# A change to a kernel

A Trainium2 kernel in Tile for eight cores. Each change is traced through the code before it is run; then its result is given, and at the end why.

## The inputs

From the reference program:

~~~python
kernel_name = 'mk_seq_preln_d1_jaxref_r2_288565'
~~~

The reference program's inputs, by name, type and shape, before any split over the cores:

~~~text
L0_attn_x: bfloat16 [4, 2048, 512]
L0_attn_ln_g: bfloat16 [512]
L0_attn_ln_b: bfloat16 [512]
L0_attn_W_qkv: bfloat16 [512, 1536]
L0_attn_b_qkv: bfloat16 [1536]
L0_attn_W_gate: bfloat16 [512, 512]
L0_attn_b_gate: bfloat16 [512]
L0_attn_W_proj: bfloat16 [512, 512]
L0_attn_b_proj: bfloat16 [512]
L0_ffn_U1: bfloat16 [512, 128]
L0_ffn_V1: bfloat16 [128, 2048]
L0_ffn_b1: bfloat16 [2048]
L0_ffn_U2: bfloat16 [2048, 128]
L0_ffn_V2: bfloat16 [128, 512]
L0_ffn_b2: bfloat16 [512]
~~~

## The kernel

This version passes the check below.

~~~python
from contextlib import ExitStack
from concourse import bass, mybir
from concourse.libnrt import (
    PhysicalAddress,
    get_dma_mask_from_physical,
    logical_to_physical_core_id,
)
from concourse.masks import make_identity
ACT = mybir.ActivationFunctionType
ALU = mybir.AluOpType
BF = mybir.dt.bfloat16
F32 = mybir.dt.float32
EPS = 1e-5
P = 128
D = 512
KT = 4
TOK = 1024
NCH = TOK // P
HB = NCH // 2
NH = 16
DFF = 2048
FT = DFF // P
def input_shard_spec():
    return {"L0_attn_x": (("core_a", "core_b"), None, None)}
def _route(arm, rank):
    base = arm.logical - arm.logical % 8
    src = arm.pa.phys
    dst = logical_to_physical_core_id(base + rank, arm.node_id_4, trn_type="TRN2")
    pa = PhysicalAddress.from_phys(dst)
    return pa.pnc, pa.rid, get_dma_mask_from_physical(src, dst)
def _bits(x):
    return bin(x).count("1")
def kernel(tc, ins, outs):
    nc = tc.nc
    x = ins["L0_attn_x"].rearrange("b t d -> (b t) d")
    out = outs[0].rearrange("b t d -> (b t) d")
    MACS = ((0,), (1, 2), (3, 4), (5, 6), (7,))
    NM = len(MACS)
    with ExitStack() as es:
        cst = es.enter_context(tc.sbuf_pool(name="cst", bufs=1))
        wrk = es.enter_context(tc.sbuf_pool(name="wrk", bufs=2))
        psO = es.enter_context(tc.psum_pool(name="psO", bufs=1))
        pss = es.enter_context(tc.psum_pool(name="pss", bufs=2))
        psn = es.enter_context(tc.psum_pool(name="psn", bufs=3))
        psq = es.enter_context(tc.psum_pool(name="psq", bufs=1))
        kin = [cst.tile([P, 132], F32, name=f"kin{i}") for i in range(2)]
        recv = [cst.tile([P, 7, D], BF, name=f"recv{c}") for c in range(NCH)]
        cc = es.enter_context(
            tc.collective(
                replica_groups=[list(range(8))],
                shared_outs=[k[:] for k in kin] + [r[:] for r in recv],
                sems=2 + NCH,
            )
        )
        pid = nc.vector.partition_id()
        tbl = cst.tile([P, 8], F32, name="tbl")
        nc.gpsimd.memset(tbl[:], 0.0)
        nc.gpsimd.memset(tbl[:].rearrange("p (a b) -> p a b", b=2)[:, :, 1:2], 1.0)
        sel = cst.tile([P, 1], F32, name="sel")
        nc.vector.tensor_copy(sel[:], tbl[:, bass.ds(pid, 1)])
        es.enter_context(tc.manual_schedule())
        xts = [cst.tile([P, HB, D], BF, name=f"xt{i}", tag=f"X{i}") for i in range(2)]
        xv = x.rearrange("(w h c p) d -> w h p c d", w=2, h=2, p=P)
        for arm in tc.SwitchCoreId([mybir.EngineType.SP], n=256):
            half = arm.logical % 2
            for c in range(0, NCH, 2):
                j = c % HB
                nc.sync.dma_start(out=xts[c // HB][:, j : j + 2, :], in_=xv[c // HB, half][:, j : j + 2, :])
        def xtc(c):
            return xts[c // HB][:, c % HB, :]
        def load_rows(name, names):
            total = sum(ins[nm].shape[0] // P for nm in names)
            t = cst.tile([total, P], BF, name=name)
            r0 = 0
            for nm in names:
                n = ins[nm].shape[0] // P
                nc.scalar.dma_start(out=t[r0 : r0 + n, :], in_=ins[nm].rearrange("(n p) -> n p", p=P))
                r0 += n
            return t
        rows_a = load_rows("rows_a", ("L0_attn_ln_g", "L0_attn_ln_b", "L0_attn_b_gate"))
        rows_b = load_rows("rows_b", ("L0_attn_b_qkv", "L0_ffn_b1"))
        b1r = load_rows("b1r", ("L0_ffn_b1",))
        lg_c, lb_c, bg_c, bq_c, bk_c, b1_c = 0, 4, 8, 12, 16, 24
        wqkv = ins["L0_attn_W_qkv"].rearrange("(k p) n -> p k n", p=P)
        def wload(name, src, eng, n=D, k=KT, tag=None):
            t = cst.tile([P, k, n], BF, name=name, tag=tag or name)
            eng.dma_start(out=t[:], in_=src)
            return t
        def bcast(name, src, eng):
            t = cst.tile([P, D], BF, name=name)
            eng.dma_start(out=t[:], in_=src.partition_broadcast(P))
            return t
        wg = wload("wg", ins["L0_attn_W_gate"].rearrange("(k p) n -> p k n", p=P), nc.sync)
        wk = wload("wk", wqkv[:, :, D : 2 * D], nc.sync)
        bproj = bcast("bproj", ins["L0_attn_b_proj"][:], nc.sync)
        wv = wload("wv", wqkv[:, :, 2 * D : 3 * D], nc.sync)
        bv = bcast("bv", ins["L0_attn_b_qkv"][2 * D : 3 * D], nc.sync)
        wq = wload("wq", wqkv[:, :, 0:D], nc.sync)
        u1 = wload("u1", ins["L0_ffn_U1"].rearrange("(k p) n -> p k n", p=P), nc.sync, n=P)
        v1 = cst.tile([P, DFF], BF, name="v1")
        nc.sync.dma_start(out=v1[:], in_=ins["L0_ffn_V1"][:])
        u2 = wload("u2", ins["L0_ffn_U2"].rearrange("(k p) n -> p k n", p=P), nc.sync, n=P, k=FT)
        v2 = cst.tile([P, D], BF, name="v2")
        nc.sync.dma_start(out=v2[:], in_=ins["L0_ffn_V2"][:])
        b2 = bcast("b2", ins["L0_ffn_b2"][:], nc.sync)
        ones = cst.tile([P, P], BF, name="ones")
        nc.gpsimd.memset(ones[:], 1.0)
        wps = psO.tile([P, 4, P], F32, name="wps", tag="O")
        for _ in range(14):
            nc.tensor.matmul(
                wps[:], lhsT=ones[:], rhs=ones[:].unsqueeze(1).to_broadcast([P, 4, P]), start=True, stop=True,
            )
        ident = cst.tile([P, P], BF, name="ident")
        make_identity(nc, ident[:])
        mhalf = cst.tile([P, 16], F32, name="mhalf")
        nc.gpsimd.memset(mhalf[:], -0.5)
        warm = cst.tile([P, 2], BF, name="warm")
        nc.scalar.activation(warm[:, 0:1], ones[:, 0:1], ACT.Sigmoid)
        bias = cst.tile([P, 40], F32, name="bias")
        def bias_T(rows, c0, n):
            bps = psn.tile([P, 512], BF, name="bps", tag="n")
            nc.tensor.transpose(bps[:, 0:n], rows[:], ident[0:n, 0:n])
            nc.scalar.copy(bias[:, c0 : c0 + n], bps[:, 0:n])
        y1 = cst.tile([P, NCH, D], BF, name="y1")
        idr = cst.tile([P, NCH, P], BF, name="idr")
        mv = cst.tile([P, NCH, 2], F32, name="mv")
        y1T = [cst.tile([P, KT, HB * P], BF, name=f"y1T{i}", tag="B") for i in range(2)]
        y2T = [cst.tile([P, KT, HB * P], BF, name=f"y2T{i}", tag="C") for i in range(2)]
        lns = {}
        def ln_stats(c0, nb):
            cs = slice(c0, c0 + nb)
            sts = []
            for c in range(c0, c0 + nb):
                st = wrk.tile([P, 6], F32, name="st", tag="st", bufs=4)
                nc.vector.bn_stats(st[:], xtc(c))
                sts.append(st)
            for j, st in enumerate(sts):
                nc.vector.bn_aggr(mv[:, c0 + j, :], st[:])
            arg = wrk.tile([P, 2, nb], F32, name="arg", tag="arg", bufs=4)
            pw = wrk.tile([P, 2, nb], F32, name="pw", tag="pw", bufs=4)
            var = mv[:, cs, 1]
            nc.vector.tensor_scalar(arg[:, 0, :], var, EPS, None, op0=ALU.add)
            nc.vector.scalar_tensor_tensor(arg[:, 1, :], arg[:, 0, :], EPS, var, op0=ALU.mult, op1=ALU.add)
            nc.gpsimd.tensor_tensor(
                pw[:].rearrange("p a b -> p (a b)"), arg[:].rearrange("p a b -> p (a b)"),
                mhalf[:, 0 : 2 * nb], op=ALU.pow,
            )
            lns[c0] = (arg, pw)
        def ln_apply(c0, nb):
            arg, pw = lns[c0]
            for j in range(nb):
                c = c0 + j
                nc.vector.tensor_scalar(
                    y1[:, c, :], xtc(c), mv[:, c, 0:1], pw[:, 0, j : j + 1],
                    op0=ALU.subtract, op1=ALU.mult,
                )
        def ln_diag(c0, nb):
            arg, pw = lns[c0]
            r2 = wrk.tile([P, nb], F32, name="r2", tag="r2")
            nc.vector.tensor_tensor(r2[:], pw[:, 0, :], arg[:, 0, :], op=ALU.mult)
            nc.vector.tensor_tensor(r2[:], r2[:], pw[:, 1, :], op=ALU.mult)
            for j in range(nb):
                nc.vector.tensor_scalar(idr[:, c0 + j, :], ident[:], r2[:, j : j + 1], None, op0=ALU.mult)
        def ln_T1(h, kt):
            t1 = pss.tile([P, 512], F32, name="t1", tag="s")
            for j in range(HB):
                c = h * HB + j
                nc.tensor.matmul(
                    t1[:, j * P : (j + 1) * P], lhsT=y1[:, c, kt * P : (kt + 1) * P], rhs=ident[:],
                    start=True, stop=True,
                )
            if h and kt % 2 == 0:
                nc.vector.tensor_copy(y1T[h][:, kt, :], t1[:])
            else:
                nc.scalar.copy(y1T[h][:, kt, :], t1[:])
        def ln_T2(h, kt):
            t2 = psn.tile([P, 512], F32, name="t2", tag="n")
            for j in range(HB):
                c = h * HB + j
                nc.tensor.matmul(
                    t2[:, j * P : (j + 1) * P], lhsT=y1[:, c, kt * P : (kt + 1) * P], rhs=idr[:, c, :],
                    start=True, stop=True,
                )
            g_ap = bias[:, lg_c + kt : lg_c + kt + 1]
            b_ap = bias[:, lb_c + kt : lb_c + kt + 1]
            if kt % 2 == 0:
                nc.vector.tensor_scalar(y2T[h][:, kt, :], t2[:], g_ap, b_ap, op0=ALU.mult, op1=ALU.add)
            else:
                nc.scalar.activation(y2T[h][:, kt, :], t2[:], ACT.Identity, scale=g_ap, bias=b_ap)
        gate = [cst.tile([P, KT, HB * P], BF, name=f"gate{i}") for i in range(2)]
        NW = 2
        W = TOK // NW
        NCW = W // P
        rec = cst.tile([P, NCH], F32, name="rec")
        rr = cst.tile([P, TOK], BF, name="rr")
        drec = [cst.tile([P, HB, P], BF, name=f"drec{i}", tag="drec") for i in range(2)]
        def proj_T(w, m, wi, src):
            ps = psn.tile([P, W], F32, name="pj", tag="n")
            for kt in range(KT):
                nc.tensor.matmul(
                    ps[:], lhsT=w[:, kt, m * P : (m + 1) * P], rhs=src[wi][:, kt, :],
                    start=(kt == 0), stop=(kt == KT - 1),
                )
            return ps
        def gate_m(wi, m):
            ps = proj_T(wg, m, wi, y1T)
            nc.scalar.activation(
                gate[wi][:, m, :], ps[:], ACT.Sigmoid,
                bias=bias[:, bg_c + m : bg_c + m + 1],
            )
        def gate_mean(wi):
            mps = psq.tile([P, 512], F32, name="mps", tag="Q")
            for j in range(NCW):
                c = wi * NCW + j
                for kt in range(KT):
                    nc.tensor.matmul(
                        mps[:, j : j + 1], lhsT=gate[wi][:, kt, j * P : (j + 1) * P], rhs=ones[:, 0:1],
                        start=(j == 0 and kt == 0), stop=(j == NCW - 1 and kt == KT - 1), skip_group_check=True,
                    )
            cw = slice(wi * NCW, (wi + 1) * NCW)
            gm = wrk.tile([P, NCW], F32, name="gm", tag="gm")
            nc.vector.tensor_scalar(gm[:], mps[:, 0:NCW], 1.0 / D, EPS, op0=ALU.mult, op1=ALU.add)
            nc.vector.reciprocal(rec[:, cw], gm[:])
            for j in range(NCW):
                c = wi * NCW + j
                nc.vector.tensor_scalar(drec[wi][:, j, :], ident[:], rec[:, c : c + 1], None, op0=ALU.mult)
        def gate_rec(wi):
            rps = psq.tile([P, 512], F32, name="rps", tag="Q")
            for j in range(NCW):
                c = wi * NCW + j
                nc.tensor.matmul(rps[:, j * P : (j + 1) * P], lhsT=ones[:], rhs=drec[wi][:, j, :], start=True, stop=True)
            nc.vector.tensor_copy(rr[:, wi * W : (wi + 1) * W], rps[:])
        def gate_norm(wi, m):
            sl = gate[wi][:, m, :]
            nc.vector.tensor_tensor(sl, sl, rr[:, wi * W : (wi + 1) * W], op=ALU.mult)
        kT = [cst.tile([P, KT, HB * P], BF, name=f"kT{i}") for i in range(2)]
        qT = [cst.tile([P, KT, HB * P], BF, name=f"qT{i}", tag=("q0", "X0")[i]) for i in range(2)]
        def qk_mm(w, bcol, m, wi):
            ps = proj_T(w, m, wi, y2T)
            u = wrk.tile([P, W], BF, name="u", tag="u", bufs=5)
            nc.scalar.activation(u[:], ps[:], ACT.Relu, bias=bias[:, bcol + m : bcol + m + 1])
            return u
        def qk_gate(u, m, wi):
            nc.vector.tensor_tensor(u[:], u[:], gate[wi][:, m, :], op=ALU.mult)
        def qk_sq(u, dst, m, wi):
            nc.scalar.activation(u[:], u[:], ACT.Square)
            nc.gpsimd.tensor_scalar(dst[wi][:, m, :], u[:], 1.0, EPS, op0=ALU.mult, op1=ALU.add)
        va = cst.tile([P, NCH, NH, 33], BF, name="va")
        ktok = {}
        kvs = cst.tile([P, NCH, 4, 33], F32, name="kvs")
        def v_tok(c):
            ps = psn.tile([P, 512], F32, name="vps", tag="n")
            for kt in range(KT):
                nc.tensor.matmul(
                    ps[:], lhsT=y2T[c // HB][:, kt, (c % HB) * P : (c % HB + 1) * P], rhs=wv[:, kt, :],
                    start=(kt == 0), stop=(kt == KT - 1),
                )
            nc.vector.tensor_tensor(
                va[:, c, :, 0:32], ps[:].rearrange("p (h e) -> p h e", e=32),
                bv[:].rearrange("p (h e) -> p h e", e=32), op=ALU.add,
            )
        def k_tr(c):
            kps = pss.tile([P, 512], BF, name="kps", tag="s") if c < HB else psn.tile([P, 512], BF, name="kps", tag="n")
            tl = slice((c % HB) * P, (c % HB + 1) * P)
            for g in range(4):
                nc.tensor.transpose(kps[:, g * P : (g + 1) * P], kT[c // HB][:, g, tl], ident[:])
            ktok[c] = wrk.tile([P, D], BF, name="ktok", tag="ktok")
            nc.scalar.copy(ktok[c][:], kps[:])
        def kv_mm(c):
            kv = psq.tile([P, 4, 33], F32, name="kv", tag="Q")
            for g in range(4):
                for i in range(4):
                    h = 4 * g + i
                    nc.tensor.matmul(
                        kv[32 * i : 32 * i + 32, g, :], lhsT=ktok[c][:, h * 32 : h * 32 + 32], rhs=va[:, c, h, :],
                        start=(g == 0), stop=(g == 3), skip_group_check=True,
                    )
            if c % HB == 0:
                nc.vector.tensor_copy(kvs[:, c], kv[:])
            else:
                nc.vector.tensor_tensor(kvs[:, c], kvs[:, c - 1], kv[:], op=ALU.add)
        xb = cst.tile([P, NCH, D], F32, name="xb")
        x1 = xb
        def add_bproj(c):
            nc.gpsimd.tensor_tensor(xb[:, c, :], xtc(c), bproj[:], op=ALU.add)
        us = {}
        def kproj(wi, m):
            us[m] = qk_mm(wk, bk_c, m, wi)
        def kfin(wi, m):
            gate_norm(wi, m)
            qk_gate(us[m], m, wi)
        def ksq(wi, m):
            qk_sq(us[m], kT, m, wi)
        uq = {}
        def qproj(wi, m):
            uq[m] = qk_mm(wq, bq_c, m, wi)
        def qfin(wi, m):
            qk_gate(uq[m], m, wi)
        def qsq(wi, m):
            qk_sq(uq[m], qT, m, wi)
        ln_stats(0, 2)
        ln_stats(2, 2)
        ln_apply(0, 2)
        ln_apply(2, 2)
        bias_T(rows_a, 0, 12)
        for kt in range(KT):
            ln_T1(0, kt)
        nc.gpsimd.memset(va[:, :, :, 32:33], 1.0)
        mask = cst.tile([P, P], BF, name="mask")
        nc.gpsimd.memset(mask[:], 1.0)
        nc.gpsimd.affine_select(
            out=mask[:], in_=mask[:], pattern=[[1, P]], compare_op=ALU.is_ge, fill=0.0,
            base=0, channel_multiplier=-1,
        )
        ln_diag(0, 2)
        ln_diag(2, 2)
        ln_stats(4, 2)
        ln_stats(6, 2)
        for c in range(4):
            add_bproj(c)
        ln_diag(4, 2)
        ln_diag(6, 2)
        for m in range(KT):
            gate_m(0, m)
        bias_T(rows_b, 12, 28)
        for kt in range(KT):
            ln_T2(0, kt)
        gate_mean(0)
        kproj(0, 0)
        kproj(0, 1)
        gate_rec(0)
        kproj(0, 2)
        kproj(0, 3)
        v_tok(0)
        kfin(0, 0)
        v_tok(1)
        kfin(0, 1)
        ksq(0, 0)
        v_tok(2)
        kfin(0, 2)
        ksq(0, 1)
        v_tok(3)
        kfin(0, 3)
        ksq(0, 2)
        ln_apply(4, 2)
        qproj(0, 0)
        ksq(0, 3)
        ln_apply(6, 2)
        qproj(0, 1)
        qfin(0, 0)
        qproj(0, 2)
        k_tr(0)
        ln_T1(1, 0)
        kv_mm(0)
        k_tr(1)
        qfin(0, 1)
        qproj(0, 3)
        qsq(0, 0)
        kv_mm(1)
        k_tr(2)
        qfin(0, 2)
        ln_T1(1, 1)
        qsq(0, 1)
        kv_mm(2)
        k_tr(3)
        qfin(0, 3)
        ln_T1(1, 2)
        ln_T1(1, 3)
        qsq(0, 2)
        kv_mm(3)
        def exchange(i):
            src = kvs[:, (i + 1) * HB - 1].rearrange("p a b -> p (a b)")
            for arm in tc.SwitchCoreId([mybir.EngineType.Pool], n=256):
                rank = arm.logical % 8
                dst, rid, msk = _route(arm, rank ^ 1)
                cc.remote_dma(kin[i][:], src, remote_sem=cc.sems[i], pid=dst, routing_id=rid, dma_engine_mask=msk)
                peer = logical_to_physical_core_id(
                    arm.logical - rank + (rank ^ 1), arm.node_id_4, trn_type="TRN2"
                )
                cc.wait_inc(cc.sems[i], _bits(get_dma_mask_from_physical(peer, arm.pa.phys)), acquire=[kin[i][:]])
        sinit = [cst.tile([P, 4, 33], F32, name=f"sinit{i}") for i in range(2)]
        stt = cst.tile([P, NCH, 4, 33], BF, name="stt")
        def carry(i):
            kv = kin[i][:].rearrange("p (a b) -> p a b", b=33)
            if i == 0:
                nc.vector.tensor_scalar(sinit[0][:], kv, sel[:, 0:1], None, op0=ALU.mult)
                nc.vector.tensor_copy(stt[:, 0], sinit[0][:])
                nc.vector.tensor_tensor(sinit[1][:], kvs[:, HB - 1], kv, op=ALU.add)
            else:
                nc.vector.scalar_tensor_tensor(
                    sinit[1][:], kv, sel[:, 0:1], sinit[1][:], op0=ALU.mult, op1=ALU.add
                )
                nc.vector.tensor_copy(stt[:, HB], sinit[1][:])
        def state(c):
            if c < NCH and c % HB:
                nc.gpsimd.tensor_tensor(stt[:, c], kvs[:, c - 1], sinit[c // HB][:], op=ALU.add)
        exchange(0)
        gate_m(1, 0)
        qsq(0, 3)
        gate_m(1, 1)
        gate_m(1, 2)
        NS = 2 * NCH
        scs = {}
        os_ = {}
        def scores(s):
            c, ip = divmod(s, 2)
            w = c // HB
            tsl = slice((c % HB) * P, (c % HB + 1) * P)
            sps = [pss.tile([P, 4, P], F32, name="sp", tag="s") for _ in range(2)]
            for g in range(4):
                for par in range(2):
                    i = 2 * ip + par
                    rs = slice(32 * i, 32 * i + 32)
                    nc.tensor.matmul(sps[par][:, g, :], lhsT=kT[w][rs, g, tsl], rhs=qT[w][rs, g, tsl], start=True, stop=True)
            sc = [wrk.tile([P, 4, P], BF, name="sc", tag="sc", bufs=6) for _ in range(2)]
            nc.vector.tensor_tensor(
                sc[0][:], sps[0][:], mask[:].unsqueeze(1).to_broadcast([P, 4, P]), op=ALU.mult
            )
            nc.scalar.copy(sc[1][:], sps[1][:])
            nc.gpsimd.affine_select(
                out=sc[1][:], in_=sc[1][:], pattern=[[0, 4], [1, P]], compare_op=ALU.is_ge,
                fill=0.0, base=0, channel_multiplier=-1,
            )
            scs[s] = sc
        def attend(s):
            c, ip = divmod(s, 2)
            w = c // HB
            tsl = slice((c % HB) * P, (c % HB + 1) * P)
            if ip == 0:
                os_[c] = wrk.tile([P, D], BF, name="o", tag="o")
            ov = os_[c][:].rearrange("p (g i d) -> p i g d", i=4, d=32)
            O = psO.tile([P, 2, 512], F32, name="O", tag="O")
            sc = scs.pop(s)
            for g in range(4):
                for par in range(2):
                    i = 2 * ip + par
                    rs = slice(32 * i, 32 * i + 32)
                    nc.tensor.matmul(
                        O[:, par, g * 33 : (g + 1) * 33], lhsT=qT[w][rs, g, tsl], rhs=stt[rs, c, g, :],
                        start=(g == 0), stop=False, skip_group_check=True,
                    )
            for par in range(2):
                i = 2 * ip + par
                for g in range(4):
                    nc.tensor.matmul(
                        O[:, par, g * 33 : (g + 1) * 33], lhsT=sc[par][:, g, :], rhs=va[:, c, 4 * g + i, :],
                        start=False, stop=(g == 3), skip_group_check=True,
                    )
            Ov = O[:, :, 0:132].rearrange("p a (g e) -> p a g e", e=33)
            den = wrk.tile([P, 2, 4], F32, name="den", tag="den")
            nc.vector.tensor_scalar(den[:], Ov[:, :, :, 32], EPS, None, op0=ALU.add)
            nc.vector.reciprocal(den[:], den[:])
            nc.vector.tensor_tensor(
                ov[:, 2 * ip : 2 * ip + 2], Ov[:, :, :, 0:32],
                den[:].unsqueeze(3).to_broadcast([P, 2, 4, 32]), op=ALU.mult,
            )
        oTs = {}
        ys = {}
        yTs = {}
        mac_of = {c: (m, j) for m, cs in enumerate(MACS) for j, c in enumerate(cs)}
        def transpose4(dst, src, eng):
            ps = psn.tile([P, 512], BF, name="tr", tag="n")
            for g in range(4):
                nc.tensor.transpose(ps[:, g * P : (g + 1) * P], src[:, g * P : (g + 1) * P], ident[:])
            pv = ps[:].rearrange("p (g t) -> p g t", g=4)
            if eng is nc.scalar:
                nc.scalar.copy(dst, pv)
            else:
                eng.tensor_copy(dst, pv)
        def o_tr(c):
            oTs[c] = wrk.tile([P, KT, P], BF, name="oT", tag="oT")
            transpose4(oTs[c][:], os_.pop(c), nc.vector if c >= NCH - 2 else nc.scalar)
        def o_proj(c):
            oT = oTs.pop(c)
            pp = psn.tile([P, 512], F32, name="pp", tag="n")
            for kt in range(KT):
                nc.tensor.matmul(
                    pp[:], lhsT=oT[:, kt, :], rhs=wp[:, kt, :], start=(kt == 0), stop=(kt == KT - 1),
                )
            nc.vector.tensor_tensor(x1[:, c, :], pp[:], xb[:, c, :], op=ALU.add)
        def o_stats(c):
            st = wrk.tile([P, 6], F32, name="st2", tag="st", bufs=4)
            mv2 = wrk.tile([P, 2], F32, name="mv2", tag="mv2")
            ve = wrk.tile([P, 1], F32, name="ve", tag="ve")
            nc.vector.bn_stats(st[:], x1[:, c, :])
            ys[c] = (st, mv2, ve)
        def o_rstd(c):
            st, mv2, ve = ys[c]
            nc.vector.bn_aggr(mv2[:], st[:])
            nc.vector.tensor_scalar(ve[:], mv2[:, 1:2], EPS, None, op0=ALU.add)
            nc.gpsimd.tensor_tensor(ve[:], ve[:], mhalf[:, 0:1], op=ALU.pow)
        def y_fin(c):
            st, mv2, ve = ys[c]
            y = wrk.tile([P, D], BF, name="y", tag="y")
            nc.vector.tensor_scalar(y[:], x1[:, c, :], mv2[:, 0:1], ve[:, 0:1], op0=ALU.subtract, op1=ALU.mult)
            nc.gpsimd.tensor_tensor(x1[:, c, :], x1[:, c, :], b2[:], op=ALU.add)
            ys[c] = y
        def y_tr(c):
            m, j = mac_of[c]
            if j == 0:
                yTs[m] = wrk.tile([P, KT, len(MACS[m]) * P], BF, name="yT", tag="yT")
            transpose4(yTs[m][:, :, j * P : (j + 1) * P], ys.pop(c), nc.vector if c >= NCH - 2 else nc.scalar)
        def ffn(mac):
            chunks = MACS[mac]
            mt = len(chunks) * P
            nf = 512 // mt
            env = {}
            tail = mac >= NM - 2
            def cp(dst, src):
                if tail:
                    nc.vector.tensor_copy(dst, src)
                else:
                    nc.scalar.copy(dst, src)
            def first():
                Pp = psn.tile([P, 512], F32, name="Pp", tag="n")
                yT = yTs.pop(mac)
                for kt in range(KT):
                    nc.tensor.matmul(
                        Pp[:, 0:mt], lhsT=u1[:, kt, :], rhs=yT[:, kt, :], start=(kt == 0), stop=(kt == KT - 1)
                    )
                env["PT"] = wrk.tile([P, mt], BF, name="PT", tag="PT")
                cp(env["PT"][:], Pp[:, 0:mt])
                env["H"] = {}
            def q_acc(f0):
                if f0 == 0:
                    env["Q"] = psq.tile([P, 512], F32, name="Qp", tag="Q")
                for f in range(f0, f0 + nf):
                    nc.tensor.matmul(
                        env["Q"][:, 0:mt], lhsT=u2[:, f, :], rhs=env["H"][f0][:, f - f0, :],
                        start=(f == 0), stop=(f == FT - 1),
                    )
            def pair(f0):
                def go():
                    hp = psn.tile([P, nf, mt], F32, name="hp", tag="n")
                    H = env["H"][f0] = wrk.tile([P, nf, mt], BF, name="H", tag="H", bufs=5)
                    in_mm = tail and (f0 // nf) % 2 == 1
                    if in_mm:
                        nc.tensor.matmul(
                            hp[:], lhsT=b1r[:], rhs=ident[0:FT, f0 : f0 + nf].unsqueeze(2).to_broadcast([FT, nf, mt]),
                            start=True, stop=False, skip_group_check=True,
                        )
                    for j in range(nf):
                        f = f0 + j
                        nc.tensor.matmul(
                            hp[:, j, :], lhsT=v1[:, f * P : (f + 1) * P], rhs=env["PT"][:],
                            start=not in_mm, stop=True, skip_group_check=in_mm,
                        )
                    if in_mm:
                        nc.scalar.activation(H[:], hp[:], ACT.Gelu_apprx_tanh)
                    else:
                        for j in range(nf):
                            f = f0 + j
                            nc.scalar.activation(
                                H[:, j, :], hp[:, j, :], ACT.Gelu_apprx_tanh,
                                bias=bias[:, b1_c + f : b1_c + f + 1],
                            )
                    if f0 >= 2 * nf:
                        q_acc(f0 - 2 * nf)
                return go
            def last():
                q_acc(FT - 2 * nf)
                q_acc(FT - nf)
                env["QT"] = wrk.tile([P, mt], BF, name="QT", tag="QT")
                cp(env["QT"][:], env["Q"][:, 0:mt])
            def final():
                res = wrk.tile([P, len(chunks), D], BF, name="res", tag="res", bufs=3)
                for cj, c in enumerate(chunks):
                    fp = psn.tile([P, 512], F32, name="fp", tag="n")
                    nc.tensor.matmul(fp[:], lhsT=env["QT"][:, cj * P : (cj + 1) * P], rhs=v2[:], start=True, stop=True)
                    nc.vector.tensor_tensor(res[:, cj, :], fp[:], x1[:, c, :], op=ALU.add)
                env["res"] = res
            def send():
                res = env["res"]
                ow = out.rearrange("(q w h c p) d -> w c h p q d", q=4, w=2, h=2, p=P)
                for arm in tc.SwitchCoreId([mybir.EngineType.Pool, mybir.EngineType.SP], n=256):
                    rank = arm.logical % 8
                    base = arm.logical - rank
                    if rank:
                        dst, rid, msk = _route(arm, 0)
                        for cj, c in enumerate(chunks):
                            cc.remote_dma(
                                recv[c][:, rank - 1], res[:, cj, :],
                                remote_sem=cc.sems[2 + c], pid=dst, routing_id=rid, dma_engine_mask=msk,
                            )
                    else:
                        n = 0
                        for r in range(1, 8):
                            src = logical_to_physical_core_id(base + r, arm.node_id_4, trn_type="TRN2")
                            n += _bits(get_dma_mask_from_physical(src, arm.pa.phys))
                        for cj, c in enumerate(chunks):
                            nc.sync.dma_start(out=ow[c // HB, c % HB, 0][:, 0], in_=res[:, cj, :])
                        for cj, c in enumerate(chunks):
                            cc.wait_inc(cc.sems[2 + c], n, acquire=[recv[c][:]])
                            nc.sync.dma_start(out=ow[c // HB, c % HB, 1], in_=recv[c][:, 0:7:2])
                            nc.sync.dma_start(out=ow[c // HB, c % HB, 0][:, 1:4], in_=recv[c][:, 1:6:2])
            return first, [pair(f0) for f0 in range(0, FT, nf)], last, final, send
        steps = {}
        busy = 0
        for mac, cs in enumerate(MACS):
            first, pairs, last, final, send = ffn(mac)
            base = 3 * (2 * cs[-1] + 4) + (1 if mac >= NM - 2 else 2)
            p0 = max(base + 2, busy)
            gap = 3 if mac in (1, 2) else 2
            seq = [(base, first)] + [(p0 + j * gap // 2, fn) for j, fn in enumerate(pairs)]
            busy = seq[-1][0] + 1
            seq += [(busy, last), (busy + 2, final), (busy + 3, send)]
            for pos, fn in seq:
                steps.setdefault(pos, []).append(fn)
        NP = max(steps) + 1
        def step(pos):
            for fn in steps.get(pos, ()):
                fn()
        def at(fn, s, lag):
            c, odd = divmod(s - lag, 2)
            if not odd and 0 <= c < NCH:
                fn(c)
        def fill(pos, *fns):
            steps.setdefault(pos, [])[:0] = [lambda fn=fn, a=a: fn(*a) for fn, *a in fns]
        fill(0, (ln_T2, 1, 0), (ln_T2, 1, 1))
        fill(1, (ln_T2, 1, 2), (ln_T2, 1, 3))
        fill(2, (gate_mean, 1), (kproj, 1, 0))
        fill(3, (kproj, 1, 1))
        fill(4, (gate_rec, 1), (kproj, 1, 2))
        fill(5, (kproj, 1, 3), (kfin, 1, 0))
        fill(6, (v_tok, 4), (ksq, 1, 0), (kfin, 1, 1))
        fill(7, (v_tok, 5), (ksq, 1, 1), (kfin, 1, 2))
        fill(8, (v_tok, 6), (ksq, 1, 2), (kfin, 1, 3))
        fill(9, (v_tok, 7), (ksq, 1, 3))
        fill(10, (qproj, 1, 0), (qproj, 1, 1))
        fill(11, (k_tr, 4), (qproj, 1, 2), (qfin, 1, 0))
        fill(12, (k_tr, 5), (kv_mm, 4), (qproj, 1, 3), (qfin, 1, 1), (qsq, 1, 0))
        fill(13, (k_tr, 6), (kv_mm, 5), (qfin, 1, 2), (qsq, 1, 1))
        fill(14, (k_tr, 7), (kv_mm, 6), (qfin, 1, 3), (qsq, 1, 2))
        fill(15, (kv_mm, 7), (exchange, 1), (qsq, 1, 3))
        fill(20, (carry, 1))
        fill(24, (add_bproj, 4))
        fill(29, (add_bproj, 5))
        fill(35, (add_bproj, 6))
        fill(41, (add_bproj, 7))
        scores(0)
        gate_m(1, 3)
        wp = wload("wp", ins["L0_attn_W_proj"].rearrange("(k p) n -> p k n", p=P), nc.sync, tag="wg")
        scores(1)
        nc.scalar.activation(warm[:, 1:2], ones[:, 0:1], ACT.Gelu_apprx_tanh)
        carry(0)
        for s in range(max(NS + 4, (NP + 2) // 3)):
            if s < NS:
                attend(s)
            at(o_rstd, s, 3)
            step(3 * s)
            at(o_tr, s, 2)
            if 0 <= s + 2 < NS:
                scores(s + 2)
            at(y_tr, s, 4)
            at(y_fin, s, 3)
            step(3 * s + 1)
            at(o_proj, s, 2)
            at(o_stats, s, 2)
            if s % 2 == 0:
                state(s // 2 + 1)
            step(3 * s + 2)
~~~

## The check

Each version is built for the chip and then run in the instruction-level simulator with its race detector on. The run must end, and the outputs must be finite and agree with the reference within bounds. A version can fail by a data race, a semaphore race, a deadlock, NaN or inf, wrong values, a read of memory that it has not written, or a refusal by the build. The simulator fills memory that was never written with NaN and refuses most reads of bytes that still belong to an earlier tile. Tile gives a tile its slot at its first write; tiles of one tag take their slots in the order in which the code first writes them, while other ready work may be reordered; a deadlock over slots is found when the kernel is built. The race detector takes semaphore waits and drains, with what follows from them, as order. Queue order serves between TensorE's matmuls and transposes, except in the row-tile case below; on another engine it does not order a compute instruction's write after an earlier compute instruction's read, whatever the distance. It also counts as data races, when nothing orders them, two engines on one PSUM bank and 32-partition quadrant, reads included; two matmuls from different row tiles of one tiling mode into one bank and quadrant; and two Pool instructions in which different Q7 cores both read or both write the same 16 partitions, the cores being counted from each operand's start partition. A wait on an engine's compute instruction covers its earlier compute instructions. Most reads of SBUF or PSUM bytes last written under another tensor's name are refused, padding included.

## Change 1, to the kernel above

~~~diff
--- before.py
+++ after.py
@@ -39,7 +39,7 @@
     with ExitStack() as es:
         cst = es.enter_context(tc.sbuf_pool(name="cst", bufs=1))
         wrk = es.enter_context(tc.sbuf_pool(name="wrk", bufs=2))
-        psO = es.enter_context(tc.psum_pool(name="psO", bufs=1))
+        psO = es.enter_context(tc.psum_pool(name="psO", bufs=2))
         pss = es.enter_context(tc.psum_pool(name="pss", bufs=2))
         psn = es.enter_context(tc.psum_pool(name="psn", bufs=3))
         psq = es.enter_context(tc.psum_pool(name="psq", bufs=1))
@@ -429,7 +429,7 @@
             if ip == 0:
                 os_[c] = wrk.tile([P, D], BF, name="o", tag="o")
             ov = os_[c][:].rearrange("p (g i d) -> p i g d", i=4, d=32)
-            O = psO.tile([P, 2, 512], F32, name="O", tag="O")
+            O = psO.tile([P, 2, 132], F32, name="O", tag="O")
             sc = scs.pop(s)
             for g in range(4):
                 for par in range(2):
@@ -437,16 +437,16 @@
                     rs = slice(32 * i, 32 * i + 32)
                     nc.tensor.matmul(
                         O[:, par, g * 33 : (g + 1) * 33], lhsT=qT[w][rs, g, tsl], rhs=stt[rs, c, g, :],
-                        start=(g == 0), stop=False, skip_group_check=True,
+                        start=(g == 0 and par == 0), stop=False, skip_group_check=True,
                     )
             for par in range(2):
                 i = 2 * ip + par
                 for g in range(4):
                     nc.tensor.matmul(
                         O[:, par, g * 33 : (g + 1) * 33], lhsT=sc[par][:, g, :], rhs=va[:, c, 4 * g + i, :],
-                        start=False, stop=(g == 3), skip_group_check=True,
+                        start=False, stop=(g == 3 and par == 1), skip_group_check=True,
                     )
-            Ov = O[:, :, 0:132].rearrange("p a (g e) -> p a g e", e=33)
+            Ov = O[:].rearrange("p a (g e) -> p a g e", e=33)
             den = wrk.tile([P, 2, 4], F32, name="den", tag="den")
             nc.vector.tensor_scalar(den[:], Ov[:, :, :, 32], EPS, None, op0=ALU.add)
             nc.vector.reciprocal(den[:], den[:])
@@ -455,6 +455,7 @@
                 den[:].unsqueeze(3).to_broadcast([P, 2, 4, 32]), op=ALU.mult,
             )
         oTs = {}
+        pps = {}
         ys = {}
         yTs = {}
         mac_of = {c: (m, j) for m, cs in enumerate(MACS) for j, c in enumerate(cs)}
@@ -472,13 +473,13 @@
             transpose4(oTs[c][:], os_.pop(c), nc.vector if c >= NCH - 2 else nc.scalar)
         def o_proj(c):
             oT = oTs.pop(c)
-            pp = psn.tile([P, 512], F32, name="pp", tag="n")
+            pp = pps[c] = psn.tile([P, 512], F32, name="pp", tag="n")
             for kt in range(KT):
                 nc.tensor.matmul(
                     pp[:], lhsT=oT[:, kt, :], rhs=wp[:, kt, :], start=(kt == 0), stop=(kt == KT - 1),
                 )
-            nc.vector.tensor_tensor(x1[:, c, :], pp[:], xb[:, c, :], op=ALU.add)
         def o_stats(c):
+            nc.vector.tensor_tensor(x1[:, c, :], pps.pop(c)[:], xb[:, c, :], op=ALU.add)
             st = wrk.tile([P, 6], F32, name="st2", tag="st", bufs=4)
             mv2 = wrk.tile([P, 2], F32, name="mv2", tag="mv2")
             ve = wrk.tile([P, 1], F32, name="ve", tag="ve")
@@ -633,10 +634,10 @@
         fill(14, (k_tr, 7), (kv_mm, 6), (qfin, 1, 3), (qsq, 1, 2))
         fill(15, (kv_mm, 7), (exchange, 1), (qsq, 1, 3))
         fill(20, (carry, 1))
-        fill(24, (add_bproj, 4))
-        fill(29, (add_bproj, 5))
-        fill(35, (add_bproj, 6))
-        fill(41, (add_bproj, 7))
+        fill(25, (add_bproj, 4))
+        fill(31, (add_bproj, 5))
+        fill(37, (add_bproj, 6))
+        fill(43, (add_bproj, 7))
         scores(0)
         gate_m(1, 3)
         wp = wload("wp", ins["L0_attn_W_proj"].rearrange("(k p) n -> p k n", p=P), nc.sync, tag="wg")
@@ -646,6 +647,7 @@
         for s in range(max(NS + 4, (NP + 2) // 3)):
             if s < NS:
                 attend(s)
+            at(o_stats, s, 3)
             at(o_rstd, s, 3)
             step(3 * s)
             at(o_tr, s, 2)
@@ -655,7 +657,6 @@
             at(y_fin, s, 3)
             step(3 * s + 1)
             at(o_proj, s, 2)
-            at(o_stats, s, 2)
             if s % 2 == 0:
                 state(s // 2 + 1)
             step(3 * s + 2)
~~~

### Trace

1. The diff, hunk by hunk.
   - `psO` goes from `bufs=1` to `bufs=2` (tag `O`, used by `wps` and `O`).
   - `O` shrinks from `[P, 2, 512]` to `[P, 2, 132]` fp32, so the `par` halves sit 132 columns apart.
   - The first matmul loop's `start` becomes `g == 0 and par == 0`; the second loop's `stop` becomes `g == 3 and par == 1`.
   - `Ov` is taken from all of `O`.
   - A dictionary `pps` is added; `o_proj` stores `pp` (tag `n`, three slots) there.
   - The add into `x1` moves from `o_proj` to the head of `o_stats`.
   - `add_bproj` for chunks 4 to 7 moves to positions 25, 31, 37, 43.
   - `o_stats` moves from lag 2, after `o_proj`, to lag 3, before `o_rstd`.

2. PSUM space. Before, tag `O` had one slot of 2*512*4 = 4096 B, two banks. Now the largest tile of the tag is `wps`, 4*128*4 = 2048 B, one bank; `O` is 2*132*4 = 1056 B and pads to one bank. Two slots give two banks. With `pss` 2, `psn` 3 and `psq` 1 the total is still 8 banks. The space fits exactly.

3. Flags in the shared bank. Can one start flag serve both halves? The matmul with g=0, par=0 clears the written-bits of the whole bank over the 128 partitions it writes. The next, g=0, par=1, writes columns 132 to 164 without a start; those bits are clear, so it overwrites. The pairs g=1 to 3 do likewise on disjoint columns, and the second loop accumulates on set bits. The Trainium skill's PSUM page describes exactly this idiom: the start only on the first matmul of the bank, with disjoint columns. Taken in issue order, the arithmetic is right.

4. Which part of the array issues these writes? For s=0: c=0, ip=0, and `rs = slice(32 * i, 32 * i + 32)` with `i = 2 * ip + par`. For par=0 the operands `qT[w][rs, g, tsl]` and `stt[rs, c, g, :]` sit on partitions 0 to 31, so K=32 and the row tile is 0. For par=1 they sit on partitions 32 to 63, row tile 1. Both have M=128 columns, so both write partitions 0 to 127, all four quadrants, in one tiling mode (32 rows by 128 columns). For s=1, ip=1, the row tiles are 2 and 3. The last trip, s=15, repeats 2 and 3.

5. Does the pair land in one bank? In the old code `O[:, 0]` was bytes 0 to 2047 of the tile and `O[:, 1]` bytes 2048 to 4095, so row tile 2ip owned one bank and row tile 2ip+1 the other. In the new code `O[:, 0]` is bytes 0 to 527 and `O[:, 1]` is bytes 528 to 1055 of the same bank. The issue order is g=0 par=0, g=0 par=1, g=1 par=0, and so on: eight matmuls alternating between two row tiles into one bank and all its quadrants.

6. Is there an order between them? All are TensorE instructions, issued back to back, with no instruction of another engine between them whose completion would order a pair. The Trainium skill's page on TensorE states that matmuls on different row groups run concurrently, starting about 4 ns apart, and its PSUM page states that different row tiles cannot access one bank at the same time, that software must keep them apart, and that such writes raise the collision error or give silently wrong sums. Tile gives two TensorE instructions queue order only, and the check excepts row tiles from what queue order serves. Disjoint columns do not help, since the conflict is by bank and quadrant. Nothing in `attend` closes the question: the first two matmuls of `attend(0)` already form the pair.

7. Comparison with `scores`. There `sps[par]` are two separate tiles of tag `s`, each `[P, 4, P]` fp32, one bank each, so the two row tiles of a trip have separate banks. `kv_mm` uses K=128 and output partitions `32 * i : 32 * i + 32`, which are column tiles on distinct quadrants. Neither shares the new pattern.

8. The second loop in `attend` has `lhsT=sc[par][:, g, :]`, K=128, full rows: a single row tile, so its members are mutually fine in one bank. It does not separate the first loop's members.

9. Slot reuse of `O`. With two slots, `attend(s)` takes a bank freed by the vector reads of `attend(s-2)`, whose last reader is the multiply into `ov`. Tile makes the write wait for that release. `wps` occupies a slot only until its last matmul. `Ov` reads columns 0 to 263, every one written by the 16 matmuls, so nothing unwritten is read.

10. Does holding `pp` longer deadlock tag `n`? `o_proj(c)` runs at s=2c+2, and its reader now comes after `step(3 * s + 2)`, position 6c+8, and `attend(2c+3)`, which takes no `n` tile. Tiles in position 6c+8: 8 holds `v_tok(4)`, one; 14 holds `k_tr(7)` and `first` of mac 0, two; 20 holds `last` of mac 0, none; 26 holds `first` of mac 1, one; 32 one pair; 38 the last pair of mac 1 and `first` of mac 2, two; 44 one pair; 50 the last pair of mac 2, one. With `pp` that is at most three live tiles, and three slots exist. No tile in between needs `pp`'s slot, so no cycle forms.

11. Does `xb` get written before the moved add reads it? `add_bproj(4)` at position 25 is in s=8; `o_stats(4)` is at s=11. Chunk 5: position 31, s=10, against s=13. Chunk 6: position 37, s=12, against 15. Chunk 7: position 43, s=14, against 17. Chunks 0 to 3 are added before the loop. `y_fin(c)` runs at the same s=2c+3 but after `o_stats` and `o_rstd`, so `ys[c]` exists and `x1` is summed. The loop runs to at least s=19, so chunk 7 is covered. The operands of the moved add are one PSUM input and one SBUF input on VectorE, which is legal.

12. Weighing. The bookkeeping around `pps`, `add_bproj`, bank totals and start flags holds. The fault is in steps 4 to 6: narrowing `O` put the inter-chunk products of two row tiles into one bank and quadrant with nothing but the TensorE queue between them. It occurs in every trip of `attend`, from the first, on every schedule. The values in issue order would be right, and the build has no evident ground for refusal, so the forecast is that the detector reports a data race on the `O` bank between the par=0 and par=1 matmuls.

Verdict before the run: it fails with a data race (chance of passing: 4 in 100).

### Result

The version failed with a data race.

~~~text
concourse.bass_interp.WorkerRaceCondition: Worker process crashed during simulation: 4 (exit code 1), 7 (exit code 1), 8 (exit code 1)
Worker 4 raised bass_rust.PsumBankConflict: PSUM bank conflict (core 3): PE WRITE(O_2236) and the earlier PE WRITE(O_2236) both use PSUM bank 1, partitions 0-31, and nothing orders them: the earlier instruction is PE instruction #522 and engine PE is only synchronized with PE instructions through #518. PSUM collision: two Tensor Engine matmuls from different row tiles (stationary operands at SBUF partitions 0 and 32, tiling mode 32x128) write the same PSUM bank quadrant (partitions 0-127 and 0-127) without ordering. The PE array runs different row tiles of one tiling mode concurrently; on trn2 [cut]
Prior Instruction I-2237 :  PE Matmult wait:S[DVE_88]>=84 out=[dt.float32@O_2236_set:[[264, 128], [1, 33]]] in=[dt.bfloat16@stt_1659_set:[[1056, 32], [1, 33]], dt.bfloat16@qT0_1234_set:[[2048, 32], [1, 128]]] start_tensor_calc=True stop_tensor_calc=False tile_size=(32, 128) tile_position=(0, 0) ldweights=False  layer=timed_kernel
Current Instruction I-2238 :  PE Matmult out=[dt.float32@O_2236_set+132:[[264, 128], [1, 33]]] in=[dt.bfloat16@stt_1659_set+33792:[[1056, 32], [1, 33]], dt.bfloat16@qT0_1234_set+65536:[[2048, 32], [1, 128]]] start_tensor_calc=False stop_tensor_calc=False tile_size=(32, 128) tile_position=(32, 0) ldweights=False  layer=timed_kernel
Prior Instruction Traceback:
File "kernel.py", line 649, in kernel
attend(s)
File "kernel.py", line 438, in attend
nc.tensor.matmul(
Current Instruction Traceback:
File "kernel.py", line 649, in ti
~~~

## Trying a fix

Steps 4 to 6 found it: I-2237 (row tile 0) and I-2238 (row tile 32, `O_2236_set+132`) share PSUM bank 1 with nothing ordering them. The repair gives each `par` its own bank within the two `O` slots; `scores` and `kv_mm` need nothing.

~~~diff
--- before.py
+++ after.py
@@ -430,5 +430,5 @@
                 os_[c] = wrk.tile([P, D], BF, name="o", tag="o")
             ov = os_[c][:].rearrange("p (g i d) -> p i g d", i=4, d=32)
-            O = psO.tile([P, 2, 132], F32, name="O", tag="O")
+            O = [psO.tile([P, 132], F32, name="O", tag="O") for _ in range(2)]
             sc = scs.pop(s)
             for g in range(4):
@@ -437,6 +437,6 @@
                     rs = slice(32 * i, 32 * i + 32)
                     nc.tensor.matmul(
-                        O[:, par, g * 33 : (g + 1) * 33], lhsT=qT[w][rs, g, tsl], rhs=stt[rs, c, g, :],
-                        start=(g == 0 and par == 0), stop=False, skip_group_check=True,
+                        O[par][:, g * 33 : (g + 1) * 33], lhsT=qT[w][rs, g, tsl], rhs=stt[rs, c, g, :],
+                        start=(g == 0), stop=False, skip_group_check=True,
                     )
             for par in range(2):
@@ -444,15 +444,16 @@
                 for g in range(4):
                     nc.tensor.matmul(
-                        O[:, par, g * 33 : (g + 1) * 33], lhsT=sc[par][:, g, :], rhs=va[:, c, 4 * g + i, :],
-                        start=False, stop=(g == 3 and par == 1), skip_group_check=True,
+                        O[par][:, g * 33 : (g + 1) * 33], lhsT=sc[par][:, g, :], rhs=va[:, c, 4 * g + i, :],
+                        start=False, stop=(g == 3), skip_group_check=True,
                     )
-            Ov = O[:].rearrange("p a (g e) -> p a g e", e=33)
-            den = wrk.tile([P, 2, 4], F32, name="den", tag="den")
-            nc.vector.tensor_scalar(den[:], Ov[:, :, :, 32], EPS, None, op0=ALU.add)
-            nc.vector.reciprocal(den[:], den[:])
-            nc.vector.tensor_tensor(
-                ov[:, 2 * ip : 2 * ip + 2], Ov[:, :, :, 0:32],
-                den[:].unsqueeze(3).to_broadcast([P, 2, 4, 32]), op=ALU.mult,
-            )
+            for par in range(2):
+                Ov = O[par][:].rearrange("p (g e) -> p g e", e=33)
+                den = wrk.tile([P, 4], F32, name="den", tag="den")
+                nc.vector.tensor_scalar(den[:], Ov[:, :, 32], EPS, None, op0=ALU.add)
+                nc.vector.reciprocal(den[:], den[:])
+                nc.vector.tensor_tensor(
+                    ov[:, 2 * ip + par], Ov[:, :, 0:32],
+                    den[:].unsqueeze(2).to_broadcast([P, 4, 32]), op=ALU.mult,
+                )
         oTs = {}
         pps = {}
~~~

Each `par` tile pads to one bank, so two row tiles never share one, and a later trip's write waits for the vector reads that free its slot. The total stays at eight banks. Each half is released separately, which the two `bufs` serve. The new risks are the per-half views and a tag `n` deadlock from the longer-held `pp`, hidden until now; at most two other `n` tiles come between, so a pass is likely. Chance of passing: 88 in 100.

The patched version passed the check.

The run confirms that a bank per `par` cures the race, and that eight banks and the longer-held `pp` pass; the patched version was not run on a chip. The deadlock risk was not "hidden until now": a deadlock over slots is found at the build, and change 1, with the same use of tag `n`, had been built and reached the simulator. "two row tiles never share one" holds only within a trip: a later trip's row tiles reuse the bank, after the vector reads. The patch gives up one bank for both halves, its single start flag and a spare `O` slot for the next trip, and doubles the vector instructions in each `attend` from three to six.

## Why change 1 failed

Different row tiles of one tiling mode may not write one PSUM bank and quadrant unordered, and the TensorE queue supplies no order there; disjoint columns do not excuse it. The rule comes from the Trainium skill's PSUM page and the check's own text. Before the change, the 512-column spacing of `O[:, 1]` protected these matmuls.

A chip would be harmed: the skill page measured error 1004 for such writes at four or more fp32 columns, and each matmul here writes 33.

The trace in hindsight. Steps 4 to 6 decided it.

Step 10 has one false detail, "8 holds `v_tok(4)`": `fill(6, (v_tok, 4), ...)` puts that at position 6, and position 8 holds `v_tok(6)`. The count of one `n` tile there still stands.

The patched version keeps the longer-lived `pp`, the moved add, the later `add_bproj` and `bufs=2` for `psO`, so the check accepts steps 10 and 11 and the space total of step 2. The single start flag for both halves (step 3) was not run to the end. Nor was the reuse in step 9, where `attend(s)` takes a bank freed by `attend(s-2)`: in the patched version one trip fills both slots, and the next waits for the reads of the trip just before it.

To carry over. When slices written by matmuls from different row tiles of one tiling mode come to share a 2 KiB bank and a quadrant, as by narrowing a PSUM tile, compare the operands' start partitions as well as the flags and columns: the TensorE queue does not order such writes.
